# A change to a kernel

A Trainium2 kernel in raw Bass. Each change is traced through the code before it is run; then its result is given, and at the end why.

## The inputs

From the reference program:

~~~python
kernel_name = 'mk_flamingo_gated_d1_seqx_r8_4a3878'
~~~

The reference program's inputs, by name, type and shape:

~~~text
x: float32 [16, 128, 128]
ctx_1024: float32 [16, 128, 128]
g_xattn: float32 [1]
g_ffn: float32 [1]
L0_xattn_Wq: float32 [128, 128]
L0_xattn_bq: float32 [128]
L0_xattn_Wk: float32 [128, 128]
L0_xattn_bk: float32 [128]
L0_xattn_Wv: float32 [128, 128]
L0_xattn_bv: float32 [128]
L0_xattn_Wo: float32 [128, 128]
L0_xattn_bo: float32 [128]
L0_ffn_gate_w: float32 [128, 8]
L0_ffn_gate_b: float32 [8]
L0_ffn_w1: float32 [8, 128, 512]
L0_ffn_b1: float32 [8, 512]
L0_ffn_w2: float32 [8, 512, 128]
L0_ffn_b2: float32 [8, 128]
~~~

## The kernel

This version passes the check below. Parts that the changes do not touch are left out, as marked.

~~~python
import numpy as np
import concourse.bass as bass
from concourse import mybir
from contextlib import ExitStack
SEQS, QLEN, D = 16, 128, 128
HEADS, HD = 16, 8
EXPERTS, HID = 8, 512
TOKENS = SEQS * QLEN
P = 128
CHUNK = 4
CT = CHUNK * QLEN
CHUNKS = SEQS // CHUNK
# ... lines 13 to 15 left out
HALVES = 2
# ... lines 17 to 22 left out
CAP = TOKENS + P
TILES = TOKENS // P + EXPERTS - 1
# ... lines 25 to 30 left out
GROUP = CHUNK
GROUPS = SEQS // GROUP
EARLY = -(-((SEQS - GROUP) * QLEN - EXPERTS * (P - 1)) // P)
LATE = TILES - EARLY
FIRST_PACK = (("wk", D), ("bk", 1), ("wq", D), ("bq", 1), ("ident", P), ("bv", 1))
VALUE_PACK = (("wv", D),)
LATE_PACK = (("wo", D), ("wog", EXPERTS), ("gate_w", EXPERTS), ("centre", P), ("wo_rows", D), ("bo_col", 1),
             ("expert_no", EXPERTS), ("region", EXPERTS), ("upto", EXPERTS * EXPERTS), ("tiles_no", TILES),
# ... lines 39 to 42 left out
def build(nc, io):
    fp32, bf16 = mybir.dt.float32, mybir.dt.bfloat16
    i32, u32 = mybir.dt.int32, mybir.dt.uint32
    ALU, ACT, AX = mybir.AluOpType, mybir.ActivationFunctionType, mybir.AxisListType
    ds = bass.ds
    rows_dram = nc.dram_tensor("rows_dram", [EXPERTS * CAP + P, RW], fp32, kind="Internal").ap()
    with ExitStack() as ctx:
# ... lines 50 to 65 left out
        (_, wog, gate_w, centre, wo_rows, bo_col, expert_no, region, upto, tiles_no, token_no, row_no, spare) = (
            field("late", LATE_PACK, n) for n, _ in LATE_PACK)
        upto = upto.rearrange("p (e f) -> p e f", e=EXPERTS)
        identb, before = (field("half", HALF_PACK, n) for n, _ in HALF_PACK)
# ... lines 70 to 77 left out
        routed = sb("routed", [P, SEQS, RW])
        ctxT = sb("ctxT", [P, TOKENS])
# ... lines 80 to 95 left out
        probs = [sb(f"probs{u}", [P, HALVES, 2, CHUNK, P]) for u in range(2)]
        oT = [sb(f"oT{u}", [P, HALVES, P]) for u in range(2)]
# ... lines 98 to 101 left out
        logit, top, shifted, escore, hit = (sb(n, E3) for n in ("logit", "top", "shifted", "escore", "hit"))
        found = sb("found", E3, u32)
        best2 = sb("best2", [P, SEQS, 2])
        chosenb = [sb(f"chosenb{g}", [P, GROUP + 1, EXPERTS], bf16) for g in range(GROUPS)]
# ... lines 106 to 108 left out
        count_i = sb("count_i", [P, EXPERTS], i32)
        full, ends, adjust, left, behind = (sb(n, [P, EXPERTS]) for n in ("full", "ends", "adjust", "left", "behind"))
        done = sb("done", [P, EXPERTS + 1])
        tab8 = sb("tab8", [P, EXPERTS, EXPERTS])
        past = sb("past", [P, LATE, EXPERTS])
        tile_e, tile_r, tile_at, tile_end = (sb(n, [P, LATE]) for n in ("tile_e", "tile_r", "tile_at", "tile_end"))
        bases, limit, limit_step = sb("bases", [P, GROUPS, EXPERTS]), sb("limit", [P, EXPERTS + 1]), sb("limit_step", [P, EXPERTS])
# ... lines 116 to 118 left out
        tab = sb("tab", [1, 2 * TILES], i32)
        R, LOADS = 6, 12
        assert EARLY < R
# ... lines 122 to 134 left out
        pairs = [ctx.enter_context(nc.psum_tensor(f"pair{i}", [P, 2 * CT], fp32)) for i in range(3)]
        act_bank, dve_bank = (ctx.enter_context(nc.psum_tensor(f"bank{i}", [P, CT], fp32)) for i in (6, 7))
        bank = [pair[:, k * CT:(k + 1) * CT] for pair in pairs for k in range(2)]
        bank += [act_bank[:, :], dve_bank[:, :]]
        pv_out = act_bank[:, 0:HALVES * P].rearrange("p (t q) -> p t q", t=HALVES)
        heads_turned = act_bank[:, 256:384]
        max_turned = act_bank[0:4 * PAIRS, 384:384 + P // 2].bitcast(bf16)
        pv_turned = dve_bank[:, 0:HALVES * P]
        projected = dve_bank[:, 256:256 + XW]
        gate_x = dve_bank[:, 392:392 + CHUNK * EXPERTS]
        ranks = dve_bank[:, 424:424 + (GROUP + 1) * EXPERTS].rearrange("p (t e) -> p t e", e=EXPERTS)
# ... lines 146 to 166 left out
        s_s2, s_exp, s_pv, s_ot, s_ott = (sem(n) for n in (
# ... lines 168 to 171 left out
        s_shift, s_gexp, s_oh, s_rank, s_routed = (sem(n) for n in (
            "gate_logits_shifted", "gate_exp_ready", "choice_ready", "ranks_ready", "row_places_ready"))
        s_scat, s_scat_last = sem("first_rows_scattered"), sem("last_rows_scattered")
        s_base = sem("next_group_bases_ready")
# ... lines 176 to 179 left out
        s_out = sem("results_stored")
# ... lines 181 to 184 left out
        class Order:
            def __init__(self, eng, s):
                self.eng, self.sem, self.n, self.at = eng, s, 0, {}
            def after(self, ins):
                self.mark(ins, None)
                self.eng.wait_ge(self.sem, self.n)
            def mark(self, ins, what):
                self.n += 1
                ins.then_inc(self.sem, 1)
                self.at[what] = self.n
            def need(self, what):
                self.eng.wait_ge(self.sem, self.at[what])
# ... lines 197 to 212 left out
        def pair_uses():
            for n in range(SEQS):
                q, _, s, _, _ = items(n)
                for t in range(HALVES):
                    if s is not None:
                        yield "shifted", s, t
# ... lines 219 to 222 left out
                if n in FRONT_Q:
                    yield "q", FRONT_Q[n], 0
        uses = list(pair_uses())
        home = {use: k % 3 for k, use in enumerate(uses)}
        ahead = {use: uses[k - 3] if k >= 3 else ("start", k, 0) for k, use in enumerate(uses)}
        for k, s in enumerate(range(SEQS - LAG_S2, SEQS)):
            for t, last in enumerate((("score", SEQS - 1, 0), ("shifted", SEQS - LAG_S2 - 1, 1))):
                home["shifted", s, t] = home[last]
                ahead["shifted", s, t] = ("shifted", s - 1, t) if k else last
        spare_pair = home["score", SEQS - 1, 1]
# ... lines 233 to 238 stand in the diff
                return bank[{"k": (0, 3), "q": (2, 5)}[n][c]]
            return bank[2 * home[n, c, 0]]
        def turned_bank(c):
            return bank[(1, 4)[c]] if c < 2 else bank[2 * home["k", c, 0] + 1]
        def value_bank(c):
            return bank[6] if c < 2 else bank[2 * home["q", c, 0] + 1]
        def group(g):
            return slice(g * GROUP, (g + 1) * GROUP)
        def out_place(t):
            if t < EARLY - 1:
                return bank[6][:, t * D:(t + 1) * D]
            return bank[5 + (t - EARLY + 1) % 2][:, 0:D]
        block = ctx.enter_context(nc.Block())
        @block.sync
        def _(sp):
# ... lines 254 to 257 left out
            def slots(c):
                zeros = io["zeros"].to_broadcast([2 * HD, PAIRS * CT])
# ... lines 260 to 288 left out
            def padding():
                sp.dma_start(b2g[:, :, :].rearrange("p e d -> p (e d)"), io["b2"].to_broadcast([P, EXPERTS * D])).then_inc(s_b2, 16)
                sp.wait_ge(s_late, 16)
                fronts = rows_dram[0:EXPERTS * CAP, :].rearrange("(e r) w -> r e w", r=CAP)[0:P]
                sp.dma_start(fronts, spare.unsqueeze(1).to_broadcast([P, EXPERTS, RW])).then_inc(s_spare, 16)
                sp.dma_start(rows_dram[EXPERTS * CAP:EXPERTS * CAP + P, :], spare).then_inc(s_spare, 16)
# ... lines 295 to 306 left out
            def load_tile(t):
                first = sp.value_load(tab[0:1, TILES + t:TILES + t + 1], min_val=0, max_val=EXPERTS * CAP)
# ... lines 309 to 311 left out
            sp.wait_ge(s_scat, 16 * (SEQS - GROUP))
            for t in range(EARLY):
# ... lines 314 to 316 left out
            sp.wait_ge(s_scat_last, 16 * GROUP)
            for t in range(EARLY, TILES):
                load_tile(t)
            sp.wait_ge(s_out, 16 * TILES)
        @block.gpsimd
        def _(pool):
            order = Order(pool, s_pool)
            G = nc.gpsimd
            order.after(G.memset(power[:, :], -0.5))
# ... lines 326 to 329 left out
            def powers(c):
# ... lines 331 to 333 left out
                order.after(G.tensor_tensor(shift[:, chunk(c)], mv[:, chunk(c), 0], rstd[:, chunk(c)], ALU.mult))
                order.after(G.tensor_scalar(shift[:, chunk(c)], shift[:, chunk(c)], -1.0, 0.0, ALU.mult, ALU.add))
                G.tensor_tensor(std[:, chunk(c)], veps[:, chunk(c)], rstd[:, chunk(c)], ALU.mult).then_inc(s_shift1, 1)
            def normalise(c):
                wait(pool, s_xt, c - RING + 1)
                for b in range(CHUNK):
                    at = c * CHUNK + b
                    ins = G.tensor_scalar(xn[c % RING][:, b, :], x[:, at, 0:D], rstd[:, at:at + 1], shift[:, at:at + 1],
                                          ALU.mult, ALU.add)
                ins.then_inc(s_xn["pool"], 1)
            def lower_parts(n, c):
# ... lines 345 to 347 left out
                order.after(G.tensor_copy(part[n][c % RING][:, 1, :], rest[n][c % RING][:, :]))
                G.tensor_tensor(part[n][c % RING][:, 2, :], rest[n][c % RING][:, :], part[n][c % RING][:, 1, :], ALU.subtract)\
                 .then_inc(s_low[n], 1)
            def add_bias(c):
                if c == 0:
                    pool.wait_ge(s_gates, 1)
                    pool.wait_ge(s_wog, 1)
                    order.after(G.tensor_tensor(box, box, gates[:, 0:1].to_broadcast([P, XW]), ALU.mult))
                pool.wait_ge(s_xg, c + 1)
                G.tensor_tensor(x[:, chunk(c), :], x[:, chunk(c), :], box.unsqueeze(1).to_broadcast([P, CHUNK, XW]), ALU.add)\
# ... lines 358 to 361 left out
            def scatter(seqs):
                for t in seqs:
                    pool.wait_ge(s_routed, t // GROUP + 1)
                    pool.indirect_dma_start(rows_dram, bass.IndirectOffsetOnAxis(ap=rowpos[:, t:t + 1], axis=0),
                                            routed[:, t, :], None).then_inc(s_scat if t < SEQS - GROUP else s_scat_last, 16)
            def split_max(n):
                pool.wait_ge(s_mx, HALVES * (n + 1))
                wait(pool, s_mt, n - 1)
                order.after(G.tensor_copy(nmax[n % 2][:, :, 0, :], smax[n % 2][:, :, :]))
                G.tensor_tensor(nmax[n % 2][:, :, 1, :], smax[n % 2][:, :, :], nmax[n % 2][:, :, 0, :], ALU.subtract)\
                 .then_inc(s_nm, 1)
            def gate_b2():
                pool.wait_ge(s_b2, 16)
                G.tensor_scalar(b2g[:, :, :].rearrange("p e d -> p (e d)"), b2g[:, :, :].rearrange("p e d -> p (e d)"),
                                gates[:, 1:2], 0.0, ALU.mult, ALU.add).then_inc(s_b2g, 1)
# ... lines 377 to 406 left out
            split_max(12)
            gate_b2()
            powers2(1)
            split_max(13)
            scatter((0, 1))
            split_max(14)
            scatter((2,))
            split_max(15)
            scatter((3,))
            powers2(2)
# ... lines 417 to 422 stand in the diff
                pool.wait_ge(s_tile[t % LOADS], 16 * (t // LOADS + 1))
                G.tensor_tensor(token[:, t:t + 1], rows[t][:, TOKEN_AT:TOKEN_AT + 1].bitcast(i32), again[:, t:t + 1], ALU.add)\
                 .then_inc(s_token, 1)
            find_tokens(0)
            for t in range(TILES):
                if t + 1 < TILES:
                    find_tokens(t + 1)
# ... lines 430 to 436 stand in the diff
            act.dma_start(packs["first"][:, :], io["first"]).then_inc(s_first, 16)
            act.dma_start(ctxT[:, 0:CT], io["ctxT"][:, 0:CT]).then_inc(s_cin[0], 16)
            act.wait_ge(s_ones, 1)
            A(junk[:, :], onesb[:, 0:1], ACT.Exp)
            act.dma_start(packs["value"][:, :], io["value"]).then_inc(s_wv, 16)
            act.dma_start(packs["late"][:, :], io["late"]).then_inc(s_late, 16)
            act.dma_start(packs["row"][:, :], io["row"].to_broadcast([P, packs["row"].shape[1]])).then_inc(s_row, 16)
            act.dma_start(packs["half"][:, :], io["half"]).then_inc(s_half, 16)
            act.wait_ge(s_first, 16)
            def high(n, c):
# ... lines 447 to 483 left out
            A(act_bank[:, :].rearrange("p (k d) -> p k d", d=P), spare[:, 0:P].unsqueeze(1).to_broadcast([P, CHUNK, P]), ACT.Copy)\
                .then_inc(s_azero, 1)
            def exponent(s, t):
                if t == 0:
                    wait(act, s_pv, s - 1)
                act.wait_ge(s_s2, HALVES * s + t + 1)
                A(probs[s % 2][:, t].rearrange("p h g q -> p (h g q)"), pairs[home["shifted", s, t]][:, :], ACT.Exp,
                  scale=HD ** -0.5).then_inc(s_exp, 1)
            def gate_exp(g):
                act.wait_ge(s_shift, g + 1)
                A(escore[:, group(g), :], shifted[:, group(g), :], ACT.Exp).then_inc(s_gexp, 1)
# ... lines 495 to 505 left out
            for n in range(SEQS):
# ... lines 507 to 525 left out
                if n - 1 in ROUTE:
                    gate_exp(ROUTE[n - 1])
# ... lines 528 to 536 left out
            act.wait_ge(s_ht, 12)
            act.wait_ge(s_mt, 16)
            copy_max(15, late_max)
            copy_heads(11, late_heads)
            exponent(13, 1)
            act.wait_ge(s_pv, 13)
            copy_sums(12)
            exponent(14, 0)
            act.wait_ge(s_pv, 14)
            copy_sums(13)
            act.wait_ge(s_ht, 13)
# ... lines 548 to 559 stand in the diff
            copy_heads(14, late_heads)
            act.wait_ge(s_ht, 16)
            copy_heads(15, late_heads)
            def copy_w1(t):
                e = act.value_load(tab[0:1, t:t + 1], min_val=0, max_val=EXPERTS - 1)
                A(w1cur[t % R], wexp[:, ds(e, 1), HC * D:WROW].rearrange("p a w -> p (a w)"), ACT.Copy).then_inc(s_w1, 1)
            def scale_rows(t):
                act.wait_ge(s_tile[t % LOADS], 16 * (t // LOADS + 1))
                wait(act, s_tt, t - R + 1)
                A(scaled[t % R], rows[t][:, 0:D], ACT.Identity, bias=rows[t][:, SHIFT_AT:SHIFT_AT + 1],
                  scale=rows[t][:, SCALE_AT:SCALE_AT + 1]).then_inc(s_z, 1)
            def turn_rows(t):
                act.wait_ge(s_tt, t + 1)
                wait(act, s_up, t - R + 1)
                A(rowsT[t % R], bank[0][:, 0:P], ACT.Copy).then_inc(s_ttc, 1)
            def relu(t):
                act.wait_ge(s_up, t + 1)
                wait(act, s_down, t - R + 1)
                for c in range(HC if t < EARLY else HC - 1):
                    ins = A(hidT[t % R][:, c, :], bank[1 + t % 2][:, c * P:(c + 1) * P], ACT.Relu,
# ... lines 580 to 583 left out
            for t in range(EARLY):
                copy_w1(t)
                if t == 1:
                    gate_exp(GROUPS - 1)
            scale_rows(0)
            for t in range(TILES + 1):
                if t + 1 < TILES and t + 1 != EARLY:
                    scale_rows(t + 1)
# ... lines 592 to 595 left out
                if t + 1 == EARLY:
                    scale_rows(t + 1)
        @block.vector
        def _(dve):
# ... lines 600 to 603 left out
            for g in range(GROUPS):
                V.memset(chosenb[g][:, GROUP, :], 0.0)
            V.memset(done[:, EXPERTS:EXPERTS + 1], 0.0)
            V.memset(again[:, 0:EARLY], 0)
            V.memset(limit[:, EXPERTS:EXPERTS + 1], float(EXPERTS * CAP + P))
            V.memset(routed[:, :, SCALE_AT:RW], 0.0)
            def first_stats(c):
# ... lines 611 to 613 left out
                order.after(ins)
                for b in range(c * CHUNK, (c + 1) * CHUNK):
                    ins = V.bn_aggr(mv[:, b, :], stats[:, b, :])
                order.after(ins)
                V.tensor_scalar(veps[:, chunk(c)], mv[:, chunk(c), 1], EPS, None, ALU.add).then_inc(s_veps, 1)
            def take_rest(n, c):
                dve.wait_ge(s_high[n], c + 1)
                wait(dve, s_low[n], c - RING + 1)
                V.scalar_tensor_tensor(out=rest[n][c % RING][:, :], in0=front_bank(n, c), scalar=bk if n == "k" else bq,
                                       in1=part[n][c % RING][:, 0, :], op0=ALU.add, op1=ALU.subtract).then_inc(s_rest[n], 1)
            def low_part(n):
                dve.wait_ge(s_mid[n], 1)
                V.tensor_tensor(part[n][0][:, 2, :], rest[n][0][:, :], part[n][0][:, 1, :], ALU.subtract).then_inc(s_low[n], 1)
            def x_gate(c, where):
                V.tensor_tensor(x[:, chunk(c), D:XW], where.rearrange("p (t e) -> p t e", e=EXPERTS),
                                std[:, chunk(c)].unsqueeze(2).to_broadcast([P, CHUNK, EXPERTS]), ALU.mult).then_inc(s_xg, 1)
            first_stats(0)
            dve.wait_ge(s_rstd, 1)
            for b in range(CHUNK - 1):
                ins = V.tensor_scalar(xn[0][:, b, :], x[:, b, 0:D], mv[:, b, 0:1], rstd[:, b:b + 1], ALU.subtract, ALU.mult)
# ... lines 634 to 638 left out
            V.tensor_copy(gwc[:, :], bank[7][:, 0:EXPERTS]).then_inc(s_gwc, 1)
# ... lines 640 to 647 left out
            def first_gates():
                dve.wait_ge(s_gox, 1)
                V.tensor_copy(wog, bank[7][:, 8:16])
                dve.wait_ge(s_row, 16)
                V.tensor_copy(bog, bank[7][:, 16:24]).then_inc(s_wog, 1)
                dve.wait_ge(s_shift1, 2)
                x_gate(0, bank[7][:, 64:96])
                x_gate(1, bank[7][:, 96:128])
                dve.wait_ge(s_gates, 1)
            turned = pv_turned.rearrange("p (j w) -> p j w", w=32)[:, :, 0:VZ].rearrange("p j (r d) -> p j r d", r=2)
            def maxima(q, t):
                if t == 0:
                    wait(dve, s_nm, q - 1)
                dve.wait_ge(s_s1, HALVES * q + t + 1)
                V.reduce_max(smax[q % 2][:, :, CHUNK * t:CHUNK * (t + 1)],
                             pairs[home["score", q, t]][:, :].rearrange("p (h g k) -> p h g k", h=2, g=CHUNK), axis=AX.X)\
# ... lines 664 to 670 left out
            def second_veps(g):
                dve.wait_ge(s_ag2, GROUP * (g + 1))
                V.tensor_scalar(veps2[:, group(g)], mv2[:, group(g), 1], EPS, None, ALU.add).then_inc(s_veps2, 1)
            GE = [P, GROUP, EXPERTS]
            def wide(a):
                return a.unsqueeze(2).to_broadcast(GE)
            def all_rows(a):
                return a.unsqueeze(1).to_broadcast(GE)
            def scale_logits(g):
                dve.wait_ge(s_rstd2, g + 1)
                of = group(g)
                order.mark(V.tensor_tensor(logit[:, of, :], routed[:, of, D:XW], wide(rstd2[:, of]), ALU.mult), "logit")
            def bias_logits(g):
                of = group(g)
                order.need("logit")
                order.mark(V.tensor_tensor(logit[:, of, :], logit[:, of, :], all_rows(gate_b), ALU.add), "logit")
            def sort_logits(g):
                order.need("logit")
                for t in range(g * GROUP, (g + 1) * GROUP):
                    ins = V.max(top[:, t, :], logit[:, t, :])
                order.mark(ins, "top")
            def shift_logits(g):
                of = group(g)
                order.need("top")
                V.tensor_tensor(shifted[:, of, :], top[:, of, :], top[:, of, 0:1].to_broadcast(GE), ALU.subtract)\
                 .then_inc(s_shift, 1)
            def find_experts(g):
                order.need("top")
                for t in range(g * GROUP, (g + 1) * GROUP):
                    ins = V.max_index(found[:, t, :], top[:, t, :], logit[:, t, :])
                order.mark(ins, "found")
            def take_best(g):
                of = group(g)
                order.need("found")
                order.mark(V.tensor_copy(best2[:, of, :], found[:, of, 0:2]), "best")
            def how_far_apart(g):
                of = group(g)
                order.need("best")
                order.mark(V.tensor_tensor(apart[:, of], best2[:, of, 1], best2[:, of, 0], ALU.subtract), "apart")
            def take_lead(g):
                of = group(g)
                dve.wait_ge(s_gexp, g + 1)
                order.need("apart")
                order.mark(V.scalar_tensor_tensor(out=lead[:, of], in0=escore[:, of, 1], scalar=0.0, in1=apart[:, of],
                                                  op0=ALU.is_gt, op1=ALU.mult), "lead")
            def pick_later(g):
                of = group(g)
                order.need("lead")
                order.mark(V.scalar_tensor_tensor(out=pickno[:, of], in0=lead[:, of], scalar=0.0, in1=best2[:, of, 0],
                                                  op0=ALU.max, op1=ALU.add), "pick")
            def mark_choice(g):
                order.need("pick")
                V.tensor_tensor(chosenb[g][:, 0:GROUP, :], all_rows(expert_no), wide(pickno[:, group(g)]), ALU.is_equal)\
                 .then_inc(s_oh, 1)
            def sum_scores(g):
                of = group(g)
                V.reduce_sum(esum[:, of], escore[:, of, :], axis=AX.X)
                V.scalar_tensor_tensor(out=w_a[:, of], in0=lead[:, of], scalar=0.0, in1=escore[:, of, 1],
                                       op0=ALU.is_gt, op1=ALU.mult)
                order.mark(V.scalar_tensor_tensor(out=w_b[:, of], in0=lead[:, of], scalar=0.0, in1=escore[:, of, 0],
                                                  op0=ALU.is_le, op1=ALU.mult), "sums")
            def invert_sums(g):
                of = group(g)
                order.need("sums")
                V.reciprocal(erec[:, of], esum[:, of])
                order.mark(V.tensor_tensor(weight[:, of], w_a[:, of], w_b[:, of], ALU.add), "weight")
            def weigh_rows(g):
                of = group(g)
                order.need("weight")
                order.mark(V.tensor_tensor(weight[:, of], weight[:, of], erec[:, of], ALU.mult), "weight")
            def scale_rows(g):
                of = group(g)
                order.need("weight")
                order.mark(V.tensor_tensor(routed[:, of, SCALE_AT], weight[:, of], rstd2[:, of], ALU.mult), "scale")
            def shift_rows(g):
                of = group(g)
                order.need("scale")
                V.scalar_tensor_tensor(out=routed[:, of, SHIFT_AT], in0=mv2[:, of, 0], scalar=-1.0, in1=routed[:, of, SCALE_AT],
                                       op0=ALU.mult, op1=ALU.mult)
# ... lines 750 to 755 left out
                take_best(g)
                how_far_apart(g)
            def weigh(g):
                take_lead(g)
                pick_later(g)
                mark_choice(g)
                sum_scores(g)
                invert_sums(g)
                weigh_rows(g)
                scale_rows(g)
# ... lines 766 to 772 stand in the diff
            def keep_chosen(g):
                of = group(g)
                order.need("hit")
                order.mark(V.tensor_tensor(hit[:, of, :], hit[:, of, :], chosenb[g][:, 0:GROUP, :], ALU.mult), "hit")
            def sum_places(g):
                of = group(g)
                order.need("hit")
                order.mark(V.reduce_sum(place[:, of], hit[:, of, :], axis=AX.X), "place")
            def round_places(g):
                of = group(g)
                order.need("place")
                V.tensor_copy(rowpos[:, of], place[:, of]).then_inc(s_routed, 1)
            def to_places(g):
                add_bases(g)
                keep_chosen(g)
                sum_places(g)
                round_places(g)
            E88 = [P, EXPERTS, EXPERTS]
            def past_ends(tiles, of_each):
                shape = [P, tiles, EXPERTS]
                order.after(V.tensor_tensor(tab8[:, :, :], upto, of_each.unsqueeze(1).to_broadcast(E88), ALU.mult))
                order.after(V.reduce_sum(ends[:, :], tab8[:, :, :], axis=AX.X))
                order.after(V.tensor_tensor(past[:, 0:tiles, :], ends[:, :].unsqueeze(1).to_broadcast(shape),
                                            tiles_no[:, 0:tiles].unsqueeze(2).to_broadcast(shape), ALU.is_le))
                order.after(V.reduce_sum(tile_e[:, 0:tiles], past[:, 0:tiles, :], axis=AX.X))
                if tiles == LATE:
                    V.tensor_tensor(past_limit[:, :, :], past[:, :, :], limit_step[:, :].unsqueeze(1).to_broadcast(shape), ALU.mult)
# ... lines 800 to 815 stand in the diff
                order.after(V.tensor_scalar(behind[:, :], behind[:, :], float(EARLY), 0.0, ALU.add, ALU.max))
                order.after(V.tensor_tensor(done[:, 0:EXPERTS], behind[:, :], full[:, :], ALU.min))
                order.after(V.tensor_tensor(behind[:, :], done[:, 1:EXPERTS + 1], done[:, 0:EXPERTS], ALU.subtract))
                V.tensor_scalar(first_at[:, :], done[:, 0:1], float(P), float(P), ALU.mult, ALU.add)
            def late_table():
                dve.wait_ge(s_base, GROUPS)
                V.tensor_tensor(limit_step[:, :], limit[:, 1:EXPERTS + 1], limit[:, 0:EXPERTS], ALU.subtract)
                order.after(V.scalar_tensor_tensor(out=count_i[:, :], in0=limit[:, 0:EXPERTS], scalar=float(P - 1), in1=region,
                                                   op0=ALU.add, op1=ALU.subtract))
                order.after(V.tensor_scalar(count_i[:, :], count_i[:, :], 7, None, ALU.arith_shift_right))
                order.after(V.tensor_copy(left[:, :], count_i[:, :]))
                order.after(V.tensor_tensor(left[:, :], left[:, :], done[:, 0:EXPERTS], ALU.subtract))
                order.after(V.tensor_tensor(adjust[:, :], behind[:, :], left[:, :], ALU.subtract))
                order.after(V.tensor_scalar(adjust[:, :], adjust[:, :], float(P), float(CAP), ALU.mult, ALU.add))
                past_ends(LATE, left[:, :])
                order.after(V.tensor_scalar(tile_at[:, :], tiles_no[:, 0:LATE], float(P), first_at[:, 0:1], ALU.mult, ALU.add))
                order.after(V.tensor_tensor(tile_r[:, :], tile_at[:, :], tile_r[:, :], ALU.add))
                order.after(V.reduce_sum(tile_end[:, :], past_limit[:, :, :], axis=AX.X))
                order.after(V.tensor_scalar(tile_end[:, :], tile_end[:, :], limit[:, 0:1], -float(P), ALU.add, ALU.add))
                V.tensor_scalar(tab[:, EARLY:TILES], tile_e[0:1, :], float(EXPERTS - 1), None, ALU.min)
                V.tensor_tensor(tab[:, TILES + EARLY:2 * TILES], tile_r[0:1, :], tile_end[0:1, :], ALU.min).then_inc(s_tabb, 1)
                order.after(V.tensor_tensor(tile_at[:, :], tile_r[:, :], tile_end[:, :], ALU.subtract))
                V.tensor_scalar(again[:, EARLY:TILES], tile_at[:, :], row_no, float(TOKENS), ALU.is_gt, ALU.mult).then_inc(s_again, 1)
            def weighted_heads(v):
# ... lines 840 to 842 left out
                V.tensor_tensor(heads_out[:, :, :, :], turned[:, :, :, 0:HD],
                                rsum[:, :, :].unsqueeze(3).to_broadcast([P, PAIRS, 2, HD]), ALU.mult).then_inc(s_norm, 1)
            def add_x(h, projected=projected):
                dve.wait_ge(s_xb, h // CHUNK + 1)
                V.scalar_tensor_tensor(out=routed[:, h, 0:XW], in0=projected, scalar=gates[:, 0:1], in1=x[:, h, :],
                                       op0=ALU.mult, op1=ALU.add).then_inc(s_x1, 1)
            for n in range(SEQS):
# ... lines 850 to 862 left out
                if g3 is not None:
                    keep_chosen(g3)
                    scale_rows(g3)
# ... lines 866 to 869 left out
                if g3 is not None:
                    sum_places(g3)
                    shift_rows(g3)
# ... lines 873 to 879 left out
                if g2 is not None:
                    sum_scores(g2)
                if g3 is not None:
                    round_places(g3)
# ... lines 884 to 889 left out
                if g2 is not None:
                    invert_sums(g2)
# ... lines 892 to 903 left out
                if n in PLACE:
                    dve.wait_ge(s_rank, PLACE[n] + 1)
# ... lines 906 to 915 left out
                if g2 is not None:
                    add_bases(g2)
                    weigh_rows(g2)
# ... lines 919 to 922 left out
            weigh_rows(1)
            moments(10)
            gather_moments(10)
            dve.wait_ge(s_rank, 2)
            add_bases(1)
            scale_rows(1)
            dve.wait_ge(s_wo, 12)
            add_x(11, late_projected)
            keep_chosen(1)
            shift_rows(1)
            moments(11)
            sum_places(1)
            gather_moments(11)
            round_places(1)
# ... lines 937 to 942 left out
            dve.wait_ge(s_wo, 13)
            add_x(12, late_projected)
            bias_logits(2)
            moments(12)
            sort_logits(2)
            gather_moments(12)
            shift_logits(2)
            find_experts(2)
            take_best(2)
            how_far_apart(2)
# ... lines 953 to 987 stand in the diff
            dve.wait_ge(s_rank, GROUPS)
            to_places(GROUPS - 1)
            late_table()
            def expert_of(t):
                return dve.value_load(tab[0:1, t:t + 1], min_val=0, max_val=EXPERTS - 1)
            def copy_w1(t, e):
                wait(dve, s_up, t - R + 1)
                wait(dve, s_ra, t - R + 1)
                V.tensor_copy(w1cur[t % R], wexp[:, ds(e, 1), HC * D:WROW].rearrange("p a w -> p (a w)")).then_inc(s_w1, 1)
            def add_b2(t, e):
                dve.wait_ge(s_tile[t % LOADS], 16 * (t // LOADS + 1))
                V.tensor_tensor(result[t], rows[t][:, 0:D], b2g[:, ds(e, 1), :].rearrange("p a d -> p (a d)"), ALU.add)\
                 .then_inc(s_xb2, 1)
            def relu(t):
# ... lines 1002 to 1004 left out
                V.tensor_scalar(hidT[t % R][:, c, :], bank[3 + t % 2][:, 0:P], w1cur[t % R][:, HID + c:HID + c + 1], 0.0,
                                ALU.add, ALU.max).then_inc(s_rv, 1)
            def add_out(t):
                dve.wait_ge(s_down, max(t + 1, EARLY - 1))
                dve.wait_ge(s_xb2, t + 1)
                V.scalar_tensor_tensor(out=result[t], in0=out_place(t), scalar=gates[:, 1:2], in1=result[t],
                                       op0=ALU.mult, op1=ALU.add).then_inc(s_res, 1)
            dve.wait_ge(s_tabb, 1)
            dve.wait_ge(s_b2g, 1)
            dve.wait_ge(s_w1, EARLY)
            AHEAD = 2
            for t in range(EARLY, EARLY + AHEAD):
                copy_w1(t, expert_of(t))
            for t in range(EARLY + AHEAD):
                add_b2(t, expert_of(t))
            for t in range(EARLY):
                add_out(t)
            for t in range(EARLY + AHEAD, TILES + 3):
                if EARLY <= t - 2 < TILES:
                    relu(t - 2)
                if EARLY <= t - 3 < TILES:
# ... lines 1026 to 1031 left out
        def _(pe):
# ... lines 1033 to 1052 left out
            def keep_warm(times, where=bank[5]):
                for k in range(times):
                    M(where, onesb[:, :], onesb[:, 0:1].to_broadcast([P, CT]), start=True, stop=True)
            pe.wait_ge(s_ones, 1)
            keep_warm(WARM)
            pe.wait_ge(s_first, 16)
            project_k(0)
            keep_warm(6)
# ... lines 1061 to 1063 left out
            keep_warm(3)
            project_q(0)
            pe.wait_ge(s_late, 16)
            M(bank[7][:, 0:EXPERTS], centre, gate_w, start=True, stop=True).then_inc(s_gwp, 1)
# ... lines 1068 to 1071 left out
            M(bank[7][:, 8:16], wo_rows, gwc[:, :], start=True, stop=True)
            M(bank[7][:, 16:24], bo_col.to_broadcast([P, P]), gwc[:, :], start=True, stop=True)
            gate_of_x(0, bank[7][:, 64:96])
            pe.wait_ge(s_xn["pool"], 1)
            turn_x(1)
            keep_warm(3)
# ... lines 1078 to 1080 left out
            def pair_free(use):
                kind, k, t = ahead[use]
                if kind == "score":
                    pe.wait_ge(s_mx, HALVES * k + t + 1)
                elif kind == "shifted":
                    pe.wait_ge(s_exp, HALVES * k + t + 1)
# ... lines 1087 to 1101 left out
            def scores(q, t):
# ... lines 1103 to 1108 left out
                out = pairs[home["score", q, t]]
# ... lines 1110 to 1112 left out
                        ins = M(out[:, at:at + P], qst[rows64(hp), c, g, u], kst[rows64(hp), c, g, u], start=True, stop=True)
                ins.then_inc(s_s1, 1)
            def shifted_scores(s, t):
                c, u = seq_of(s)
                if t == 0:
                    pe.wait_ge(s_mrow[s % 4], 16 * (s // 4 + 1))
                pair_free(("shifted", s, t))
                out = pairs[home["shifted", s, t]]
                for g in range(CHUNK * t, CHUNK * (t + 1)):
                    for hp in range(2):
# ... lines 1123 to 1129 stand in the diff
                    ins = M(ranks[:, b + 1:, :], onesb[:, :], chosenb[g][:, b:b + 1, :].to_broadcast([P, GROUP - b, EXPERTS]),
                            start=False, stop=b == GROUP - 1)
                ins.then_inc(s_rank, 1)
            def weigh_values(v, pv_out=pv_out):
                pe.wait_ge(s_exp, HALVES * (v + 1))
                pe.wait_ge(s_vc, v // CHUNK + 1)
                for half in range(HALVES):
                    for r in range(2):
                        for j in range(CHUNK):
                            ins = M(pv_out[32 * j:32 * j + VZ, half, :], vall[:, v, CHUNK * half + j, VZ * r:VZ * (r + 1)],
# ... lines 1140 to 1147 left out
            def turn_sums(v):
                pe.wait_ge(s_ot, v + 1)
                for half in range(HALVES):
# ... lines 1151 to 1155 left out
            for n in range(SEQS):
# ... lines 1157 to 1175 left out
                if n == 0:
                    pe.wait_ge(s_vc, 1)
                    project_v(1)
                    gate_of_x(1, bank[7][:, 96:128]).then_inc(s_gox, 1)
# ... lines 1180 to 1191 left out
                if v is not None or h is not None or n in FRONT_G or n in PLACE:
# ... lines 1193 to 1196 left out
                    wait(pe, s_base, len([k for k in PLACE if k < n]))
# ... lines 1198 to 1203 left out
                if n in PLACE:
                    rank(PLACE[n])
            shifted_scores(13, 0)
            shifted_scores(13, 1)
            pe.wait_ge(s_mx, HALVES * SEQS)
# ... lines 1209 to 1216 left out
            rank(1)
# ... lines 1218 to 1220 left out
            pe.wait_ge(s_base, 2)
            turn_sums(12)
            weigh_values(13)
            pe.wait_ge(s_mtc, 16)
            turn_heads(12, late_heads)
            turn_sums(13)
            pe.wait_ge(s_x1, 12)
            project_out(12, late_projected)
            shifted_scores(15, 0)
            turn_heads(13, late_heads)
# ... lines 1231 to 1245 stand in the diff
            project_out(14, late_projected)
            pe.wait_ge(s_htc, 15)
            turn_heads(15, late_heads)
            pe.wait_ge(s_x1, 15)
            project_out(15, late_projected)
            pe.wait_ge(s_ot, 16)
# ... lines 1252 to 1260 stand in the diff
                wait(pe, s_ttc, t)
                T(bank[0][:, 0:P], scaled[t % R], ident).then_inc(s_tt, 1)
            def up(t):
                pe.wait_ge(s_ttc, t + 1)
                pe.wait_ge(s_w1, t + 1)
                wait(pe, s_ra, t - 1)
                wait(pe, s_rv, t - 1 - EARLY)
                for c in range(HC):
                    out = bank[1 + t % 2][:, c * P:(c + 1) * P] if t < EARLY or c < HC - 1 else bank[3 + t % 2][:, 0:P]
                    ins = M(out, w1cur[t % R][:, c * P:(c + 1) * P], rowsT[t % R], start=True, stop=True)
                ins.then_inc(s_up, 1)
            def down(t):
                if t == EARLY:
                    pe.wait_ge(s_tabb, 1)
                e = pe.value_load(tab[0:1, t:t + 1], min_val=0, max_val=EXPERTS - 1)
                if t >= EARLY:
                    pe.wait_ge(s_res, t - 1)
                    pe.wait_ge(s_rv, t - EARLY + 1)
# ... lines 1279 to 1290 left out
def kernel(x, ctx_1024, g_xattn, g_ffn, L0_xattn_Wq, L0_xattn_bq, L0_xattn_Wk, L0_xattn_bk, L0_xattn_Wv, L0_xattn_bv,
# ... lines 1292 to 1303 left out
    spare[:, TOKEN_AT] = np.full(P, TOKENS, np.int32).view(f)
    minus = np.zeros((2 * HD, PAIRS * CT), ml_dtypes.bfloat16)
    minus[0:2 * HD:4] = -1
    values = {
        "wq": by_parity(a["wq"]).T, "wk": by_parity(a["wk"]).T, "wv": a["wv"].T, "wo": a["wo"].T,
        "wog": np.zeros((D, EXPERTS), f), "wo_rows": a["wo"], "bo_col": a["bo"][:, None], "bog": np.zeros((1, EXPERTS), f),
        "centre": (np.eye(D) - np.full((D, D), 1 / D)).astype(f),
# ... lines 1311 to 1314 left out
        "expert_no": np.tile(e.astype(f), (P, 1)), "region": np.tile((e * CAP + P).astype(f), (P, 1)),
        "upto": np.tile((e[None, :] <= e[:, None]).astype(f).reshape(1, -1), (P, 1)),
        "tiles_no": np.tile(np.arange(TILES, dtype=f), (P, 1)),
# ... lines 1318 to 1320 left out
    arrays = {
        **{n: np.concatenate([values[k] for k, _ in fields], axis=1)
           for n, fields in (("first", FIRST_PACK), ("value", VALUE_PACK), ("late", LATE_PACK), ("half", HALF_PACK), ("row", ROW_PACK))},
        "zeros": np.zeros((1, PAIRS * CT), ml_dtypes.bfloat16), "minus": minus, "b2": a["b2"].reshape(1, -1),
        "x": a["x"].transpose(1, 0, 2), "ctxT": a["ctx"].transpose(2, 0, 1).reshape(D, TOKENS),
        "wexp": np.concatenate([a["w2"].reshape(EXPERTS, HC, P, D).transpose(0, 2, 1, 3).reshape(EXPERTS, P, HC * D), a["w1"],
                                a["b1"].reshape(EXPERTS, HC, P).transpose(0, 2, 1)], axis=2).reshape(EXPERTS * P, WROW),
# ... lines 1328 to 1334 left out
    io["out"] = nc.dram_tensor("out", [TOKENS, D], mybir.dt.float32, kind="ExternalOutput").ap()
# ... lines 1336 to 1338 left out
~~~

## The check

Each version is built for the chip and then run in the instruction-level simulator with its race detector on. The run must end, and the outputs must be finite and agree with the reference within bounds. A version can fail by a data race, a semaphore race, a deadlock, NaN or inf, wrong values, a read of memory that it has not written, or a refusal by the build. The simulator fills memory that was never written with NaN and refuses most reads of bytes that still belong to an earlier tile. The race detector takes semaphore waits and drains, with what follows from them, as order. Queue order serves between TensorE's matmuls and transposes, except in the row-tile case below; on another engine it does not order a compute instruction's write after an earlier compute instruction's read, whatever the distance. It also counts as data races, when nothing orders them, two engines on one PSUM bank and 32-partition quadrant, reads included; two matmuls from different row tiles of one tiling mode into one bank and quadrant; and two Pool instructions in which different Q7 cores both read or both write the same 16 partitions, the cores being counted from each operand's start partition. A wait on an engine's compute instruction covers its earlier compute instructions. Most reads of SBUF or PSUM bytes last written under another tensor's name are refused, padding included.

## Change 1, to the kernel above

~~~diff
--- before.py
+++ after.py
@@ -233,6 +233,7 @@
         assert sorted({home["shifted", SEQS - 1, 0], home["shifted", SEQS - 1, 1], spare_pair}) == [0, 1, 2]
         late_turned, late_projected = bank[2 * spare_pair], bank[2 * spare_pair + 1][:, 0:XW]
         late_sums = bank[2 * home["shifted", SEQS - 1, 0]][:, 0:HALVES * P].rearrange("p (t q) -> p t q", t=HALVES)
+        late_ranks = bank[2 * home["shifted", SEQS - 1, 0] + 1][:, 0:(GROUP + 1) * EXPERTS].rearrange("p (t e) -> p t e", e=EXPERTS)
         late_heads, late_max = late_turned[:, 0:P], late_turned[0:4 * PAIRS, P:P + P // 2].bitcast(bf16)
         def front_bank(n, c):
             if c < 2:
@@ -417,6 +418,7 @@
             scatter((4, 5, 6, 7, 8, 9, 10, 11))
             powers2(3)
             scatter((12, 13, 14, 15))
+            last_token = pool.to_reg(TOKENS - 1)
             def find_tokens(t):
                 if t == EARLY:
                     pool.wait_ge(s_again, 1)
@@ -430,7 +432,7 @@
                 pool.wait_ge(s_token, t + 1)
                 pool.wait_ge(s_res, t + 1)
                 pool.indirect_dma_start(io["out"], bass.IndirectOffsetOnAxis(ap=token[:, t:t + 1].bitcast(u32), axis=0), result[t], None,
-                                        bounds_check=TOKENS - 1, oob_is_err=False).then_inc(s_out, 16)
+                                        bounds_check=last_token, oob_is_err=False).then_inc(s_out, 16)
         @block.scalar
         def _(act):
             A = nc.scalar.activation
@@ -548,12 +550,12 @@
             copy_heads(12, late_heads)
             exponent(14, 1)
             exponent(15, 0)
+            gate_exp(2)
             exponent(15, 1)
             act.wait_ge(s_pv, 15)
             copy_sums(14)
             act.wait_ge(s_ht, 14)
             copy_heads(13, late_heads)
-            gate_exp(2)
             act.wait_ge(s_pv, 16)
             copy_sums(15, late_sums)
             act.wait_ge(s_ht, 15)
@@ -766,7 +768,7 @@
                 shift_rows(g)
             def base(g):
                 return region if g == 0 else bases[:, g, :] if g < GROUPS else limit[:, 0:EXPERTS]
-            def add_bases(g):
+            def add_bases(g, ranks=ranks):
                 of = group(g)
                 order.mark(V.tensor_tensor(hit[:, of, :], ranks[:, 0:GROUP, :], all_rows(base(g)), ALU.add), "hit")
                 V.tensor_tensor(base(g + 1), ranks[:, GROUP, :], base(g), ALU.add).then_inc(s_base, 1)
@@ -800,16 +802,46 @@
                 order.after(V.tensor_tensor(past[:, 0:tiles, :], past[:, 0:tiles, :],
                                             adjust[:, :].unsqueeze(1).to_broadcast(shape), ALU.mult))
                 order.after(V.reduce_sum(tile_r[:, 0:tiles], past[:, 0:tiles, :], axis=AX.X))
-            def early_counts():
+            def count_rows():
                 dve.wait_ge(s_base, GROUPS - 1)
-                order.after(V.tensor_tensor(count_i[:, :], base(GROUPS - 1), region, ALU.subtract))
-                order.after(V.tensor_scalar(count_i[:, :], count_i[:, :], 7, None, ALU.arith_shift_right))
-                order.after(V.tensor_copy(full[:, :], count_i[:, :]))
-                order.after(V.tensor_scalar(adjust[:, :], full[:, :], -float(P), float(CAP), ALU.mult, ALU.add))
-            def early_table():
-                past_ends(EARLY, full[:, :])
-                V.tensor_scalar(tab[:, 0:EARLY], tile_e[0:1, 0:EARLY], float(EXPERTS - 1), None, ALU.min)
-                order.after(V.tensor_scalar(tile_at[:, 0:EARLY], tiles_no[:, 0:EARLY], float(P), float(P), ALU.mult, ALU.add))
+                order.mark(V.tensor_tensor(count_i[:, :], base(GROUPS - 1), region, ALU.subtract), "count")
+            def count_tiles():
+                order.need("count")
+                order.mark(V.tensor_scalar(count_i[:, :], count_i[:, :], 7, None, ALU.arith_shift_right), "count")
+            def count_full():
+                order.need("count")
+                order.mark(V.tensor_copy(full[:, :], count_i[:, :]), "full")
+            def adjust_starts():
+                order.need("full")
+                order.mark(V.tensor_scalar(adjust[:, :], full[:, :], -float(P), float(CAP), ALU.mult, ALU.add), "adjust")
+            def spread_full():
+                order.mark(V.tensor_tensor(tab8[:, :, :], upto, full[:, :].unsqueeze(1).to_broadcast(E88), ALU.mult), "ends")
+            def sum_ends():
+                order.need("ends")
+                order.mark(V.reduce_sum(ends[:, :], tab8[:, :, :], axis=AX.X), "ends")
+            early_shape = [P, EARLY, EXPERTS]
+            def mark_past():
+                order.need("ends")
+                order.mark(V.tensor_tensor(past[:, 0:EARLY, :], ends[:, :].unsqueeze(1).to_broadcast(early_shape),
+                                           tiles_no[:, 0:EARLY].unsqueeze(2).to_broadcast(early_shape), ALU.is_le), "past")
+            def number_experts():
+                order.need("past")
+                order.mark(V.reduce_sum(tile_e[:, 0:EARLY], past[:, 0:EARLY, :], axis=AX.X), "tile_e")
+            def step_past():
+                order.need("tile_e")
+                order.need("adjust")
+                order.mark(V.tensor_tensor(past[:, 0:EARLY, :], past[:, 0:EARLY, :],
+                                           adjust[:, :].unsqueeze(1).to_broadcast(early_shape), ALU.mult), "past")
+                order.mark(V.tensor_scalar(tile_at[:, 0:EARLY], tiles_no[:, 0:EARLY], float(P), float(P), ALU.mult, ALU.add), "tile_at")
+            def sum_steps():
+                order.need("past")
+                order.mark(V.reduce_sum(tile_r[:, 0:EARLY], past[:, 0:EARLY, :], axis=AX.X), "tile_r")
+            def write_experts():
+                order.mark(V.tensor_scalar(tab[:, 0:EARLY], tile_e[0:1, 0:EARLY], float(EXPERTS - 1), None, ALU.min), "tab")
+            def write_starts():
+                order.need("tile_at")
+                order.need("tile_r")
+                order.need("tab")
                 V.tensor_tensor(tab[:, TILES:TILES + EARLY], tile_at[0:1, 0:EARLY], tile_r[0:1, 0:EARLY], ALU.add).then_inc(s_taba, 1)
             def early_done():
                 order.after(V.tensor_tensor(behind[:, :], full[:, :], ends[:, :], ALU.subtract))
@@ -953,35 +985,45 @@
             take_lead(2)
             pick_later(2)
             mark_choice(2)
+            sum_scores(2)
+            dve.wait_ge(s_rank, 3)
+            add_bases(2, late_ranks)
+            invert_sums(2)
+            keep_chosen(2)
+            weigh_rows(2)
+            sum_places(2)
+            scale_rows(2)
+            round_places(2)
+            shift_rows(2)
             dve.wait_ge(s_ott, 15)
-            dve.wait_ge(s_rank, 3)
             weighted_heads(14)
-            add_bases(2)
-            sum_scores(2)
-            keep_chosen(2)
-            invert_sums(2)
-            sum_places(2)
+            count_rows()
             dve.wait_ge(s_wo, 14)
             add_x(13, late_projected)
-            weigh_rows(2)
+            count_tiles()
             moments(13)
-            scale_rows(2)
+            count_full()
             gather_moments(13)
-            shift_rows(2)
-            round_places(2)
+            adjust_starts()
+            spread_full()
             dve.wait_ge(s_ott, 16)
             weighted_heads(15)
+            sum_ends()
             dve.wait_ge(s_wo, 15)
             add_x(14, late_projected)
+            mark_past()
             moments(14)
+            number_experts()
             gather_moments(14)
-            early_counts()
+            step_past()
+            sum_steps()
             dve.wait_ge(s_wo, 16)
             add_x(15, late_projected)
+            write_experts()
             moments(SEQS - 1)
+            write_starts()
             gather_moments(SEQS - 1)
             second_veps(GROUPS - 1)
-            early_table()
             choose(GROUPS - 1)
             early_done()
             weigh(GROUPS - 1)
@@ -1123,7 +1165,7 @@
                         at = CT * hp + P * (g % CHUNK)
                         ins = M(out[:, at:at + P], kst[rows64(hp), c, g, u], qst[rows64(hp), c, g, u], start=True, stop=True)
                 ins.then_inc(s_s2, 1)
-            def rank(g):
+            def rank(g, ranks=ranks):
                 pe.wait_ge(s_oh, g + 1)
                 M(ranks, before, chosenb[g][:, :, :], start=True, stop=False)
                 for b in range(GROUP):
@@ -1231,15 +1273,15 @@
             shifted_scores(15, 1)
             pe.wait_ge(s_ot, 14)
             weigh_values(14)
+            pe.wait_ge(s_exp, HALVES * 15 + 1)
+            rank(2, late_ranks)
             weigh_values(15, late_sums)
             pe.wait_ge(s_norm, 14)
             turn_sums(14)
-            rank(2)
             pe.wait_ge(s_x1, 13)
             project_out(13, late_projected)
             pe.wait_ge(s_htc, 14)
             turn_heads(14, late_heads)
-            pe.wait_ge(s_base, 3)
             pe.wait_ge(s_norm, 15)
             turn_sums(15)
             pe.wait_ge(s_x1, 14)
@@ -1252,9 +1294,8 @@
             pe.wait_ge(s_veps2, GROUPS)
             keep_warm(12, bank[2 * home["shifted", SEQS - 1, 0]])
             pe.wait_ge(s_x1, SEQS)
-            pe.wait_ge(s_routed, GROUPS - 1)
             rank(GROUPS - 1)
-            keep_warm(5, bank[2 * home["shifted", SEQS - 1, 0]])
+            keep_warm(2, bank[2 * home["shifted", SEQS - 1, 0]])
             pe.wait_ge(s_wexp, 16 * EXPERTS)
             def turn_rows(t):
                 pe.wait_ge(s_z, t + 1)
~~~

### Trace

**Step 1. The hunks in order.**
- Shared names: `late_ranks` is a 40-column view (5 × 8 fp32) of `bank[2 * home["shifted", 15, 0] + 1]`.
- Pool: `last_token = pool.to_reg(TOKENS - 1)`, passed as `bounds_check`.
- Scalar: `gate_exp(2)` moves from after `copy_heads(13)` to between `exponent(15, 0)` and `exponent(15, 1)`. It touches `s_shift` and `s_gexp`.
- Vector: `add_bases` gains a `ranks` argument.
- Vector: `early_counts` and `early_table` become twelve small functions using `order.mark`/`order.need` over `count_i`, `full`, `adjust`, `tab8`, `ends`, `past`, `tile_*`, `tab` and `s_taba`.
- Vector tail: the group 2 work moves ahead of `weighted_heads(14)`, and the order of its pieces changes. It touches `s_rank`, `s_base`, `s_routed` and `routed`.
- Tensor: `rank` gains an argument. `rank(2, late_ranks)` moves before `weigh_values(15, late_sums)`, behind `s_exp >= 31`. The waits `s_base >= 3` and `s_routed >= 3` go, and the last `keep_warm` is 2 instead of 5.

**Step 2. The bank of `late_ranks`.** Call the pair A = `home["shifted", 15, 0]`. Its last printed contents are the shifted scores of (15, 0), read over both banks by `exponent(15, 0)`. That call increments `s_exp` to 2·15+0+1 = 31. The PE waits `s_exp, HALVES * 15 + 1` = 31 before `rank(2, late_ranks)`, so the scores are consumed before the overwrite. `weigh_values(15, late_sums)` then writes bank 2A, while the DVE reads bank 2A+1. The assert on the three pairs keeps (15, 1) and the spare pair off A. No bank is shared there.

**Step 3. Accumulation flags.** `rank` starts with `start=True` over all 40 columns and then adds with `start=False`. The Trainium skill's PSUM page says the first flag clears `has_written` over the whole 2 KiB bank in the written quadrants. No other group is open in bank 2A+1, so the sums stand.

**Step 4. Can the moved waits form a cycle?** ACT `gate_exp(2)` needs `s_shift >= 3` from `shift_logits(2)`. That follows `add_x(12)`, which needs `s_wo >= 13` from `project_out(12)`. The PE issues `project_out(12)` before `shifted_scores(15, 0)`. `exponent(15, 0)` needs `s_s2 >= 31`, also already issued by then. `shifted_scores(15, 1)` follows (14, 1), whose exponent precedes `exponent(15, 0)` on ACT. `rank(2)` needs `s_oh >= 3`, hence `s_gexp >= 3`, hence that ACT work. The DVE then waits `s_rank >= 3` without holding anything which the PE needs for `weigh_values(14)` (`s_ot >= 14`, `s_exp >= 30`). The chain has a start, and no printed edge returns to it.

**Step 5. Removed PE waits.** Was `s_base >= 3` guarding `turn_sums(15)`? It kept the PE off `dve_bank` while the DVE read ranks there. The reads of group 2 are now in bank 2A+1, and `s_norm >= 15` covers `weighted_heads(14)`. `rank(3)` goes to `dve_bank` after `s_x1 >= 16`, which follows `weighted_heads(15)` and `add_bases(1)` on the DVE. Later FFN writes sit behind `s_z`, which needs `s_tile`, the loads after `s_scat >= 192`, and `s_routed >= 3`. That comes after both reads of `late_ranks`. The `keep_warm` matmuls write only bank 2A, behind the shown `s_ot >= 16`.

**Step 6. The split early table.** `count_rows` waits `s_base >= 3` and reads `bases[:, 3, :]`. `count_tiles`, `count_full` and `adjust_starts` each need the mark before. `spread_full` comes after `adjust_starts`, which waited on "full". `step_past` overwrites `past` after needing "tile_e", the mark of its reader. `write_experts` reads `tile_e`, already waited for. `write_starts` needs "tile_at", "tile_r" and "tab". `early_done` reads `full` and `ends`, both waited for earlier. These close.

**Step 7. Pool register.** `to_reg` is made once, before the `find_tokens` loop, and nothing printed rewrites it. The Trainium skill does not say how the bound is encoded; nothing printed speaks against a register.

**Step 8. The new order of group 2 on the DVE.** The lines now read:
`scale_rows(2)`, `round_places(2)`, `shift_rows(2)`.
Before, `shift_rows(2)` came ahead of `round_places(2)`. Groups handled in the loop (`shift_rows(g3)` before `round_places(g3)`) and group 1 keep that older order. Does anything consume the shift column once `s_routed` rises?

`round_places(2)` ends with `V.tensor_copy(rowpos[:, of], place[:, of]).then_inc(s_routed, 1)`, taking `s_routed` from 2 to 3. `scatter` for t = 8, 9, 10, 11 runs `pool.wait_ge(s_routed, t // GROUP + 1)`, which is 3, and then an indirect DMA whose source is `routed[:, t, :]`, all RW columns. `shift_rows(2)` writes `routed[:, 8:12, SHIFT_AT]`. That column is part of the scattered row, since the tiles loaded later use `rows[t][:, SHIFT_AT:SHIFT_AT + 1]` as a bias.

**Step 9. Is there any other edge?** The increment belongs to the instruction before `shift_rows(2)`, so it covers `scale_rows(2)` and earlier work but not the later write. `shift_rows` has no increment or mark of its own in its printed body. The Pool queue reaches t = 8 with `scatter((4, ..., 11))`, directly after `powers2(2)`. `powers2(3)`, whose input is made later on the DVE, comes only after this scatter. For t = 4 to 7 the value is 2 and `shift_rows(1)` precedes `round_places(1)`. For t = 12 to 15 `weigh(3)` precedes `to_places(3)`. Only group 2 is exposed: four DMA reads against one DVE write, with nothing between. `order.need("scale")` in `shift_rows` waits for the scale column and gives no edge towards Pool.

**Step 10. Weighing.** A DVE write and the DMA reads of the same SBUF bytes are unordered on every schedule. The race detector should report it whichever lands first. If the DMA read first, the old content is the initial 0.0 of `V.memset(routed[:, :, SCALE_AT:RW], 0.0)`, giving finite wrong values, but the race is met first. The PSUM and deadlock questions closed. The forecast is a data race on `routed[:, 8:12, SHIFT_AT]`.

Verdict before the run: it fails with a data race (chance of passing: 4 in 100).

### Result

The version failed with a data race.

~~~text
RaceCondition: Single-core race (core 0)
READ(routed) without proper synchronization with prior op WRITE(routed) which is DVE instruction #256, but this READ is only synchronized with DVE instructions through #255. The current op is SDMA packets on SWDGE queue 0 (qPoolDynamic) engines 0,1,2,3,4,5,6,7,8,9,10,11,12,13,14,15 (#8 on engine 0).
Prior Instruction I-2019 : DVE TensorScalarPtr wait:S[dve_own_order]>=53 out=[dt.float32@routed_set+1289:[[2304, 128], [144, 4]]] in=[dt.float32@mv2_set+16:[[32, 128], [2, 4]], -1, dt.float32@routed_set+1288:[[2304, 128], [144, 4]]] op0=AluOpType.mult reverse0=False op1=AluOpType.mult reverse1=False apply_transpose=False is_tensor_scalar_addr=False is_scalar_tensor_tensor=True is_tensor_tensor_scan=False negate_second_output=False 
Current Instruction I-740 :  PL DMACopy out=[dt.float32@rows_dram_set:[[144, 17536], [1, 144]]] in=[dt.float32@routed_set+1152:[[2304, 128], [1, 144]], dt.uint32@rowpos_set+8:[[16, 128], [1, 1]], R[Pool_last_index_738]] queue=qPoolDynamic mode=Copy oob_is_err=True cce_op=AluOpType.bypass single_packet=False ant_dge_precooked=False  update:S[first_rows_scattered]+=16
~~~

## Trying a fix

Step 8 found this. Offset 1289 is 8·144 + 137, the shift column of t = 8, inside the scatter's read of 144 floats from 1152. DVE #256 is `shift_rows(2)`; #255 is `round_places(2)`, which raises `s_routed`. The repair tried here is to put that write before the increment.

~~~diff
--- before.py
+++ after.py
@@ -994,6 +994,6 @@
             sum_places(2)
             scale_rows(2)
+            shift_rows(2)
             round_places(2)
-            shift_rows(2)
             dve.wait_ge(s_ott, 15)
             weighted_heads(14)
~~~

The `s_routed` increment now sits on an instruction after the shift write, so `s_routed >= 3` covers that write for t = 8 to 11. `shift_rows(2)` keeps its wait on "scale", and `round_places(2)` its wait on "place"; no mark or count changes. The remaining risk is a fault hidden behind this one: the new bank of ranks, the removed PE waits, the split table or the bound register. The printed edges of these close, so a pass is likely. Chance of passing: 88 in 100.

The patched version passed the check.

The run confirms that the write of the shift column was the only fault the check meets; the patched version was not run on a chip. The patch cures the fault and adds no wait. It gives up only the head start of `round_places(2)` over `shift_rows(2)`, so `s_routed` rises one DVE instruction later. The other printed groups already keep this order. No run tested the other hunks one by one.

## Why change 1 failed

The rule comes from the check: a wait on an engine's compute instruction covers its earlier compute instructions, not a later one. In the first kernel `shift_rows(2)` stood directly before `round_places(2)`, so the increment of `s_routed` covered the whole row that Pool scatters.

A chip has no edge here either: the Trainium skill's architecture page says engines run in parallel, synchronised only by semaphores. A DMA reading early would scatter the initial 0.0 as the shift. How often a chip would lose this race was not measured.

The trace in hindsight. The forecast of a data race was right. Steps 8 and 9 decided it and hold: the swapped order, the increment sitting on `round_places(2)`, and the Pool wait of 3 for t = 8.

Step 7 left the handling of a register bound open; the patched version keeps `last_token` and passes, which settles that doubt for the build and the simulator only. The pass also shows that `late_ranks`, the dropped `s_base` and `s_routed` waits, and the split early table of steps 2 to 6 raise nothing there. Step 4 claimed only that no printed edge closes a cycle, with many queue lines left out. The 0.0 result of step 10 is not run.

To carry over. When instructions are reordered around one that carries the increment, list every column the consumer reads (here a whole `routed` row) and check that each writer still stands at or before the increment, or is ordered before the read by another wait.
